# A change to a kernel

A Trainium2 kernel in raw Bass. Each change is traced through the code before it is run; then its result is given, and at the end why.

## The inputs

From the reference program:

~~~python
kernel_name = 'mk_xattn_ffn_d1_seqx_r8_5f9640'
~~~

The reference program's inputs, by name, type and shape:

~~~text
x: float32 [64, 128, 128]
ctx_768: float32 [64, 77, 96]
L0_xattn_W_d2v: float32 [128, 96]
L0_xattn_b_d2v: float32 [128]
L0_xattn_W_img: float32 [128, 128]
L0_xattn_b_img: float32 [128]
L0_xattn_W_txt: float32 [128, 128]
L0_xattn_b_txt: float32 [128]
L0_xattn_W_att0: float32 [64, 128]
L0_xattn_b_att0: float32 [64]
L0_xattn_W_att1: float32 [64, 128]
L0_xattn_b_att1: float32 [64]
L0_xattn_W_f1: float32 [512, 256]
L0_xattn_b_f1: float32 [512]
L0_xattn_W_f2: float32 [128, 512]
L0_xattn_b_f2: float32 [128]
L0_ffn_router_w: float32 [8, 128]
L0_ffn_W1: float32 [8, 128, 512]
L0_ffn_b1: float32 [8, 512]
L0_ffn_W2: float32 [8, 512, 128]
L0_ffn_b2: float32 [8, 128]
~~~

## The kernel

This version passes the check below. Parts that the changes do not touch are left out, as marked.

~~~python
from contextlib import ExitStack
import numpy as np
import concourse.bass as bass
from concourse import mybir
F32 = mybir.dt.float32
BF16 = mybir.dt.bfloat16
I32 = mybir.dt.int32
I16 = mybir.dt.int16
ALU = mybir.AluOpType
ACT = mybir.ActivationFunctionType
AX = mybir.AxisListType.X
P = 128
B = 64
S = 128
E = 128
CT = 77
DC = 96
KV = 64
FF = 512
NC = FF // P
NX = 8
T = B * S
GB = 4
G = B // GB
GT = GB * S
GC = GB * CT
CP = 112
CJ = B * CT // CP
CAP = int(np.ceil(T / NX * 1.25))
NT = T // P + NX
USED = NT - 1
RING = 12
DEPTH = 4
LAG = 10
HS = G // 2
SC = 16
NQ = CJ // 4
QC = 4 * CP
NP = 4
PC = B * CT // NP
XP = 8
OWN = (0, 3, 6)
AG = 5
GR = 4
XW = E + 2
MAGIC = 12582912.0
EPS = 1e-5
LEVELS = 7
HALF = 4 ** LEVELS
HT = 16
FAR = 32768
WIDTHS = (DC, E, E, E, E, NC * 2 * E, FF)
COUNTS = (E * DC, E * E, E * E, KV * E, KV * E, FF * 2 * E, E * FF)
D2V, IMG, TXT, ATT0, ATT1, F1, F2 = range(7)
NSMALL = 7 + NC + 3
Q_CTX, Q_VIS, Q_IMG, Q_X, Q_CAT, Q_H = range(6)
def wait(eng, sem, value):
    if not isinstance(value, int) or value > 0:
        eng.wait_ge(sem, value)
def wait_alone(eng, sem, value, passed):
    if not isinstance(value, int) or value > 0:
        eng.wait_ge(sem, value)
        eng.sem_inc(passed, 1)
def for_loop(eng, start, end, body):
    with eng.Fori(start, end) as i:
        body(i)
class Chain:
    def __init__(self, eng, sem):
        self.eng, self.sem, self.base, self.count = eng, sem, 0, 0
    def link(self, ins):
        ins.then_inc(self.sem, 1)
        self.count += 1
    def join(self):
        self.eng.wait_ge(self.sem, self.base + self.count)
    def loop(self, start, end, per, body):
        first = self.base + self.count
        with self.eng.Fori(start, end) as i:
            self.base, self.count = (i - start) * per + first, 0
            body(i)
            assert self.count == per, self.count
        self.base, self.count = first + (end - start) * per, 0
def xattn_moe(nc, x, ctx_in, weights, biases, router_w, W1, b1, W2, b2, out):
    rows = nc.dram_tensor("token_rows", (T, XW), F32).ap()
    with ExitStack() as stack:
        def sb(name, shape, dtype=F32):
            return stack.enter_context(nc.sbuf_tensor(name, shape, dtype))
        def sem(name):
            return stack.enter_context(nc.semaphore(name))
        psum = stack.enter_context(nc.psum_tensor("psum", [P, 8, 512], F32))
# ... lines 90 to 110 left out
        attT = sb("attT", [P, 2, 2, KV], BF16)
        f1T = sb("f1T", [P, 2, FF], BF16)
        f2T = sb("f2T", [P, NC, E], BF16)
        small_w = sb("small_w", [NX + NX * NC, E])
# ... lines 115 to 146 left out
        def take(n):
            at[0] += n
            return keys[:, at[0] - n:at[0]]
        fused0 = [take(GT) for _ in range(GR)]
        fused1 = [take(GT) for _ in range(GR)]
        kT = [[take(GC) for _ in range(GR)] for _ in range(2)]
        ktok = [[take(GB * P)[0:CT + 1, :] for _ in range(n)] for n in (2, GR)]
        qb_f = qb[:, :].bitcast(F32)
        prob = [[qb_f[:, (2 * l + n) * GC:(2 * l + n + 1) * GC].rearrange("p (b c) -> p b c", b=GB)
                 for n in range(2)] for l in range(2)]
        probT = [sb(f"probT{l}", [CT + 1, GT]) for l in range(2)]
# ... lines 158 to 167 left out
        def route(n):
            return big[:, n * 512:(n + 1) * 512]
# ... lines 170 to 174 left out
        def take_f(n):
            cut[0] += n
            return xqT_f[:, cut[0] - n:cut[0]]
# ... lines 178 to 223 left out
        s_tr = sem("transposed")
        s_trc = sem("transposed_copied")
        s_trd = sem("transposed_copied_vector")
        s_mm = sem("linear_done")
# ... lines 228 to 312 left out
        WOFF = [sum(WIDTHS[:k]) for k in range(7)]
        def wslice(t, k):
            return t[0:KV if k in (ATT0, ATT1) else P, WOFF[k]:WOFF[k] + WIDTHS[k]]
        def bank(n, width=512, rows_=P):
            return psum[0:rows_, n, 0:width]
        def bank_b(n):
            return psum[:, n, :].bitcast(BF16)
        def c4(i):
            return bass.ds(i * GC, GC)
        def g4(i):
            return bass.ds(i * GT, GT)
        def attention_steps(loop, step):
            for t in range(GR - 1):
                step(t, t, t)
            loop(1, G // GR, lambda r: [step(r * GR + (n - 1), (n - 1) % GR, G - 2) for n in range(GR)])
            for t in range(G - 1, G + 3):
                step(t, t % GR, t)
        def hidden_steps(loop, step):
            for t in range(-1, 5):
                step(t, t % 2, t)
            loop(0, (G - 6) // 2, lambda r: [step(r * 2 + (5 + n), (5 + n) % 2, G - 2) for n in range(2)])
            for t in range(G - 1, G + 4):
                step(t, t % 2, t)
# ... lines 336 to 376 left out
        def _(pool):
# ... lines 378 to 391 left out
            for m in (ident, ident_b):
                pool.affine_select(out=m[:, :], in_=m[:, :], compare_op=ALU.not_equal, fill=1.0, base=0,
                                   pattern=[[-1, P]], channel_multiplier=1).then_inc(s_const, 1)
            pool.affine_select(out=not_before_b[:, :], in_=not_before_b[:, :], compare_op=ALU.is_gt, fill=-1.0, base=0,
                               pattern=[[1, P]], channel_multiplier=-1).then_inc(s_const, 1)
            for d in range(-(P // NX) + 1, P // NX):
                pool.affine_select(out=same_expert[:, :], in_=same_expert[:, :], compare_op=ALU.not_equal, fill=1.0,
                                   base=NX * d, pattern=[[-1, P]], channel_multiplier=1).then_inc(s_cc, 1)
                pool.wait_ge(s_cc, 5 + d + P // NX)
# ... lines 401 to 412 left out
            pool.iota(tile_no[:, :], pattern=[[1, NT]], base=0, channel_multiplier=0,
                      allow_small_or_imprecise_dtypes=True).then_inc(s_const, 1)
            pool.iota(tile_no_b[:, :], pattern=[[1, NT]], base=0, channel_multiplier=0,
                      allow_small_or_imprecise_dtypes=True).then_inc(s_const, 1)
            pool.iota(row_no_b[:, :], pattern=[[1, P]], base=0, channel_multiplier=0,
                      allow_small_or_imprecise_dtypes=True).then_inc(s_const, 1)
            pool.iota(part_no[:, :], pattern=[[0, 1]], base=0, channel_multiplier=1,
                      allow_small_or_imprecise_dtypes=True).then_inc(s_const, 1)
            pool.iota(turn_no[:, :], pattern=[[1, B]], base=1, channel_multiplier=0,
                      allow_small_or_imprecise_dtypes=True).then_inc(s_const, 1)
            pool.wait_ge(s_mmc, 2 * NQ + 2)
            v = feat[:, :].rearrange("p (b a c) -> p b a c", b=B, a=CT // 11)
            so_far = qb_f[:, 4 * GC:4 * GC + B * 11].rearrange("p (b c) -> p b c", b=B)
            parts = [v[:, :, a, :] for a in range(CT // 11)] + [so_far[:, :, c] for c in range(1, 11)]
            for n, new in enumerate(parts[1:]):
# ... lines 428 to 432 left out
            def norm(l, i, n):
                pool.wait_ge(s_r[l], i + 1)
                pr = prob[l][n % 2]
                pool.tensor_tensor(pr, pr, arec[:, l, :].unsqueeze(2).to_broadcast([P, GB, CT]), ALU.mult
                                   ).then_inc(s_p[l], 1)
            def residual(i):
                xr = xall[:, bass.ds(i * GB, GB), 0:E]
                pool.tensor_tensor(xr, xr, bf2[:, :].unsqueeze(1).to_broadcast([P, GB, E]), ALU.add).then_inc(s_res, 1)
            def step(t, n, last):
                if last < G:
                    norm(0, t, n)
                if 2 <= last < G + 2:
                    norm(1, t - 2, n + 2)
                if last < G:
                    residual(t)
            pool.wait_ge(s_small, 16 * NSMALL)
# ... lines 449 to 458 left out
            def gather(a):
                n = a % RING
                wait(pool, s_prep, a - RING + 1)
                pool.indirect_dma_start(xg[n], None, rows, bass.IndirectOffsetOnAxis(ap=src_of[:, a:a + 1], axis=0)
                                        ).then_inc(s_g[n], 16)
            def scatter(a):
                n = a % RING
                pool.wait_ge(s_y, a + 1)
                pool.indirect_dma_start(out_rows, bass.IndirectOffsetOnAxis(ap=dst_of[:, a:a + 1], axis=0), y[n], None,
                                        bounds_check=T - 1, oob_is_err=False).then_inc(s_o[n], 16)
# ... lines 469 to 476 left out
        def _(act):
            def linear(src_bank, dst, k, b):
                return act.activation(dst, src_bank, ACT.Identity, bias=bcol[:, b:b + 1], scale=scale[:, k:k + 1])
# ... lines 480 to 484 left out
            def scale_up(dst, src, k, done):
                act.activation(dst, src, ACT.Identity, bias=magic[0:dst.shape[0], :],
                               scale=inv[0:dst.shape[0], k:k + 1]).then_inc(done, 1)
            act.wait_ge(s_const, 15)
            act.activation(warm[:, :], magic[0:1, :], ACT.Identity, scale=0.0)
# ... lines 490 to 497 left out
            act.copy(attT[:, :, :, :], bank_b(0)[:, 3 * P:4 * P].rearrange("p (l k) -> p l k", l=2)
                     .unsqueeze(2).to_broadcast([P, 2, 2, KV])).then_inc(s_wT, 1)
            for k in range(NQ):
                act.wait_ge(s_tr, k + 1)
                act.copy(qa[0:DC, QC * k:QC * k + QC], bank_b(3 + k % 2)[0:DC, 0:QC]).then_inc(s_trc, 1)
            def linears(first, k):
                for n in range(NQ):
                    act.wait_ge(s_mm, first + n + 1)
                    linear(bank(5 + (first + n) % 2, QC), feat[:, QC * n:QC * n + QC], k, k).then_inc(s_mmc, 1)
# ... lines 507 to 509 left out
            act.wait_ge(s_wtr, 2)
            act.copy(f1T[:, :, :], bank_b(1).rearrange("p (h f) -> p h f", h=2)).then_inc(s_wT, 1)
            act.wait_ge(s_wtr, 3)
            act.copy(f2T[:, :, :], bank_b(2)[:, 0:FF].rearrange("p (c d) -> p c d", c=NC)).then_inc(s_wT, 1)
            act.wait_ge(s_wtr, 4)
            act.copy(small_wT[:, :], bank(7, NX + NX * NC)).then_inc(s_wT, 1)
            act.copy(rw_wide[:, P - NX:P], psum[:, 7, 0:NX]).then_inc(s_rw, 1)
            act.wait_ge(s_var, 1)
            act.activation(tmp[:, 3, :], tmp[:, 2, :], ACT.Sqrt).then_inc(s_std, 1)
            def normalise(n):
                act.wait_ge(s_rs0, 2)
                for t in range(n * XP, (n + 1) * XP):
                    m = act.activation(xn[:, t, :], xall[:, t, 0:E], ACT.Identity, bias=tmp[:, 0, t:t + 1],
                                       scale=xall[:, t, E + 1:E + 2])
                m.then_inc(s_xn, 1)
            for n in range(3):
                normalise(n)
            act.wait_ge(s_inv, Q_VIS + 1)
            for n in range(NP):
                scale_up(scaled[:, PC * n:PC * n + PC], feat[:, PC * n:PC * n + PC], Q_VIS, s_fs)
            act.wait_ge(s_sc, 2)
            linears(NQ, IMG)
            for n in range(3, AG):
                normalise(n)
            act.wait_ge(s_inv, Q_IMG + 1)
            for n in range(NP):
                scale_up(scaled[:, PC * n:PC * n + PC], feat[:, PC * n:PC * n + PC], Q_IMG, s_fs)
            def scale_tokens(k, done):
                act.wait_ge(s_inv, k + 1)
                w = T // XP
                for n in range(XP):
                    if n not in OWN:
                        scale_up(big[:, w * n:w * n + w], big[:, w * n:w * n + w], k, done)
            act.activation(warm[:, :], magic[0:1, :], ACT.Exp, scale=0.0)
            scale_tokens(Q_X, s_xs)
            w = T // XP
            for n in range(XP // 2):
                act.wait_ge(s_tr, NQ + n + 1)
                act.copy(xqT[:, w * n:w * n + w], bank_b(n)).then_inc(s_trc, 1)
            act.sem_inc(s_pt[0], 1)
            act.sem_inc(s_pt[1], 1)
            def operands(i, n):
                act.wait_ge(s_fmm, i + 1)
                wait(act, s_up[0], i - (GR - 2))
                linear(bank(0), fused0[n % GR], TXT, TXT).then_inc(s_f, 1)
                for l in range(2):
                    act.wait_ge(s_kmm[l], i + 1)
                    wait(act, s_smm[l], i - (GR - 1))
                    linear(bank(1 + l, GC), kT[l][n % GR], ATT0 + l, ATT0 + l).then_inc(s_k[l], 1)
            def key_tokens(i, n):
                act.wait_ge(s_kt, i + 1)
                for l in range(2):
                    wait(act, s_av[l], i - (GR - 2) if l else i)
                    v = bank(7, GB * P, CT).rearrange("p (b l k) -> p b l k", b=GB, l=2)[:, :, l:l + 1, :]
                    m = act.activation(ktok[l][n % (GR if l else 2)][0:CT, :].rearrange("p (b a k) -> p b a k", b=GB, a=2),
                                       v.to_broadcast([CT, GB, 2, KV]), ACT.Copy,
                                       scale=scale[0:CT, ATT0 + l:ATT0 + l + 1])
                m.then_inc(s_ktc, 1)
            def exp(l, i, n):
                act.wait_ge(s_sub[l], i + 2)
                pr = prob[l][n % 2]
                act.activation(pr, pr, ACT.Exp, scale=float(E) ** -0.5).then_inc(s_e[l], 1)
            def probs_out(l, i):
                act.wait_ge(s_t[l], i + 2)
                act.wait_ge(s_av[l], i + 1)
                act.copy(probT[l][0:CT, :], bank(3 + l, 512, CT)).then_inc(s_pt[l], 1)
            def step(t, n, last):
                if 1 <= last < G + 1:
                    probs_out(0, t - 1)
                if last < G:
                    exp(0, t, n)
                if 3 <= last:
                    probs_out(1, t - 3)
                if 2 <= last < G + 2:
                    exp(1, t - 2, n + 2)
                if last < G - 1:
                    operands(t + 1, n + 1)
                if last < G:
                    key_tokens(t, n)
            act.wait_ge(s_sc, 4)
            act.wait_ge(s_p1, 2)
            operands(0, 0)
            attention_steps(lambda a, b, body: for_loop(act, a, b, body), step)
            scale_tokens(Q_CAT, s_cs)
            with act.Fori(0, G // 2) as r:
                for n in range(2):
                    for pair in range(2):
                        act.wait_ge(s_h, (r * 2 + n) * 2 + (pair + 1))
                        act.copy(hint[pair][:, bass.ds(r * 2 + n, 1), :, :].rearrange("p g c n -> p (g c) n"),
                                 psum[:, 4 * n + 2 * pair:4 * n + 2 * pair + 2, :]).then_inc(s_hcp, 1)
            act.wait_ge(s_sc, 6)
            def relu(h, c):
                products = hint[c // 2][:, 2 * h:2 * h + 2, c % 2, :]
                act.activation(u[h % 2][:, c, :].rearrange("p (g n) -> p g n", g=2), products, ACT.Relu,
                               bias=h_bias[:, c:c + 1], scale=h_scale[:, :]).then_inc(s_relu, 1)
            def sqrt2(k):
                act.wait_ge(s_var2, k + 1)
                act.activation(tmp[:, 3, 0:SC], tmp[:, 2, 0:SC], ACT.Sqrt).then_inc(s_std2, 1)
            def x1T_out(i):
                act.wait_ge(s_x2t, i + 1)
                wait(act, s_lt, i - 1)
                act.copy(xsT[i % 2], bank(2 + i % 2)).then_inc(s_x2c, 1)
            for h in range(-1, HS + 1):
                if h + 1 < HS:
                    wait(act, s_hq, h)
                    relu(h + 1, 0)
                    relu(h + 1, 1)
                if h >= 1:
                    x1T_out(2 * h - 2)
                    if h % 2 == 1 and h >= 3:
                        sqrt2((h - 3) // 2)
                if h + 1 < HS:
                    relu(h + 1, 2)
                    relu(h + 1, 3)
                if h >= 1:
                    x1T_out(2 * h - 1)
            act.wait_ge(s_lt, G)
            act.copy(route(9), bank(4)).then_inc(s_ltc, 1)
            sqrt2(B // SC - 1)
            act.wait_ge(s_d, 1)
            act.activation(route(0), route(0), ACT.Exp).then_inc(s_ex, 1)
            for i in range(B // HT):
                act.wait_ge(s_ht, i + 1)
                act.activation(hot_tile[:, i * HT:(i + 1) * HT, 0, :], hot[:, i * HT:(i + 1) * HT, :], ACT.Copy,
                               scale=part_no[:, :]).then_inc(s_hp, 1)
            def gathered_out(a, n):
                act.wait_ge(s_gt, a + 1)
                wait(act, s_l1, a - (DEPTH - 1))
                act.copy(gT[n % DEPTH], bank(n % 2, P)).then_inc(s_gc, 1)
            def hidden_out(a, n):
                act.wait_ge(s_l1, a + 1)
                wait(act, s_l2, a - (DEPTH - 1))
                for c in range(NC - 1):
                    m = act.activation(hT[n % DEPTH][:, P * c:P * c + P], bank(2 + n % 2)[:, P * c:P * c + P],
                                       ACT.Relu, bias=b1_now[n % DEPTH][:, c:c + 1])
                m.then_inc(s_hc, 1)
            gathered_out(0, 0)
            gathered_out(1, 1)
            for a in range(RING):
                gathered_out(a + 2, a + 2)
                hidden_out(a, a)
            with act.Fori(1, NT // RING - 1) as r:
                for n in range(RING):
                    gathered_out(r * RING + (n + 2), n + 2)
                    hidden_out(r * RING + n, n)
            for a in range(NT - RING, USED):
                if a + 2 < USED:
                    gathered_out(a + 2, a + 2)
                hidden_out(a, a)
        @block.tensor
        def _(pe):
            pe.sem_inc(s_trc, 2)
            pe.sem_inc(s_mmc, 2)
            def spread_max(k):
                pe.wait_ge(s_amax, k + 1)
                pe.transpose(psum[0:1, 7, 0:P], amax[:, k:k + 1], ident[:, :]).then_inc(s_grow, 1)
                pe.wait_ge(s_gm, k + 1)
                pe.matmul(psum[:, 7, P + k:P + k + 1], ones[0:1, :], gmax[0:1, k:k + 1],
                          start=True, stop=True).then_inc(s_gcol, 1)
            pe.wait_ge(s_const, 15)
            spread_max(Q_CTX)
            pe.wait_ge(s_wsum, 7)
            pe.matmul(bank(6, 7), ones[:, :], wsum[:, :], start=True, stop=True).then_inc(s_wtot, 1)
            pe.wait_ge(s_wq, 5)
            for k in (D2V, IMG, TXT):
                pe.transpose(bank_b(0)[0:WIDTHS[k], P * k:P * k + P], wslice(wq, k), ident_b[:, :])
            pe.transpose(bank_b(0)[:, 3 * P:3 * P + KV], wslice(wq, ATT0), ident_b[0:KV, 0:KV])
            pe.transpose(bank_b(0)[:, 3 * P + KV:4 * P], wslice(wq, ATT1), ident_b[0:KV, 0:KV]).then_inc(s_wtr, 1)
            cq = ctx_q.rearrange("p (j d) -> p j d", j=CJ)
            for k in range(NQ):
                pe.wait_ge(s_trc, k + 1)
                pe.wait_ge(s_cq, (4 * k + 3) * NP // CJ + 1)
                for j in range(4):
                    m = pe.transpose(bank_b(3 + k % 2)[0:DC, CP * j:CP * j + CP], cq[:, 4 * k + j, :],
                                     ident_b[0:CP, 0:CP])
                m.then_inc(s_tr, 1)
            pe.wait_ge(s_wq, 7)
            f1q = wslice(wq, F1).rearrange("p (c h i) -> p c h i", c=NC, h=2)
            for c in range(NC):
                for h in range(2):
                    m = pe.transpose(bank_b(1)[:, h * FF + c * P:h * FF + c * P + P], f1q[:, c, h, :], ident_b[:, :])
            m.then_inc(s_wtr, 1)
            f2q = wslice(wq, F2).rearrange("p (c i) -> p c i", c=NC)
            for c in range(NC):
                m = pe.transpose(bank_b(2)[:, c * P:c * P + P], f2q[:, c, :], ident_b[:, :])
            m.then_inc(s_wtr, 1)
            pe.wait_ge(s_small, 16 * NSMALL)
            pe.wait_ge(s_inv, Q_CTX + 1)
            pe.wait_ge(s_rwm, 1)
            pe.transpose(bank(7, NX + NX * NC), small_w[:, :], ident[0:NX + NX * NC, 0:NX + NX * NC]).then_inc(s_wtr, 1)
            def linears(first, w, src, pieces=None):
                for n in range(NQ):
                    pe.wait_ge(s_mmc, first + n + 1)
                    if pieces is not None:
                        pe.wait_ge(pieces, (QC * n + QC - 1) // PC + 1)
                    pe.matmul(bank(5 + (first + n) % 2, QC), w, src[:, QC * n:QC * n + QC],
                              start=True, stop=True).then_inc(s_mm, 1)
            pe.wait_ge(s_wT, 3)
            pe.wait_ge(s_trc, NQ + 2)
            linears(0, wT[0:DC, 0:P], qa[0:DC, :])
            pe.wait_ge(s_wT, 6)
            pe.wait_ge(s_rw, 1)
            spread_max(Q_VIS)
            linears(NQ, wT[:, P:2 * P], qb, s_vq)
            spread_max(Q_IMG)
            spread_max(Q_X)
            pe.wait_ge(s_trc, NQ + 2)
            pe.wait_ge(s_mmc, 2 * NQ + 2)
            w = T // XP
            for n in range(XP):
                pe.wait_ge(s_xq, n + 1)
                for j in range(B // XP):
                    m = pe.transpose(bank_b(n)[:, P * j:P * j + P], tok_b[:, w * n + P * j:w * n + P * j + P],
                                     ident_b[:, :])
                m.then_inc(s_tr, 1)
            for l in range(2):
                pe.sem_inc(s_av[l], 1)
                pe.sem_inc(s_t[l], 1)
            def project(i):
                wait(pe, s_f, i)
                pe.matmul(bank(0), wT[:, 2 * P:3 * P], xqT[:, g4(i)], start=True, stop=True).then_inc(s_fmm, 1)
            def keys_product(l, i):
                wait(pe, s_sub[l], i + 1 if l == 0 else i - 1)
                wait(pe, s_k[l], i)
                pe.matmul(bank(1 + l, GC), attT[:, l, :, :].rearrange("p a k -> p (a k)"), qa[:, c4(i)],
                          start=True, stop=True).then_inc(s_kmm[l], 1)
            def key_tokens_product(i, n):
                wait(pe, s_ktc, i)
                for b in range(GB):
                    m = pe.matmul(bank(7, GB * P, CT)[:, P * b:P * b + P].rearrange("p (l k) -> p l k", l=2),
                                  qa[:, bass.ds(i * GC + CT * b, CT)], attT[:, :, 0, :], start=True, stop=True)
                m.then_inc(s_kt, 1)
            def scores(l, i, n, keys_read):
                pe.wait_ge(s_f if l == 0 else s_up[0], i + 1 + l)
                pe.wait_ge(s_k[l], keys_read)
                src = fused1 if l else fused0
                for b in range(GB):
                    m = pe.matmul(bank(1 + l)[:, CT * b:CT * b + CT], src[n % GR][:, P * b:P * b + P],
                                  kT[l][n % GR][:, CT * b:CT * b + CT], start=True, stop=True)
                m.then_inc(s_smm[l], 1)
            def turn(l, i, n):
                pe.wait_ge(s_p[l], i + 1)
                pe.wait_ge(s_pt[l], i + 1)
                for b in range(GB):
                    m = pe.transpose(bank(3 + l, 512, CT)[:, P * b:P * b + P], prob[l][n % 2][:, b, :], ident[:, :])
                m.then_inc(s_t[l], 1)
            def attend(l, i, n):
                pe.wait_ge(s_pt[l], i + 2)
                pe.wait_ge(s_ktc, i + 1)
                pe.wait_ge(s_up[l], i + 1)
                for b in range(GB):
                    m = pe.matmul(bank(5 + l)[:, P * b:P * b + P],
                                  ktok[l][n % (GR if l else 2)][:, P * b:P * b + P],
                                  probT[l][:, P * b:P * b + P], start=True, stop=True)
                m.then_inc(s_av[l], 1)
            def step(t, n, last):
                if last < G:
                    scores(0, t, n, t + 1)
                if 2 <= last < G + 2:
                    scores(1, t - 2, n + 2, t + 1 if last < G else G)
                if 1 <= last < G + 1:
                    turn(0, t - 1, n + 1)
                if 3 <= last:
                    turn(1, t - 3, n + 1)
                if last < G - 1:
                    project(t + 1)
                    keys_product(0, t + 1)
                if 1 <= last < G + 1:
                    attend(0, t - 1, n - 1)
                if last < G - 1:
                    keys_product(1, t + 1)
                if 3 <= last:
                    attend(1, t - 3, n - 3)
                if last < G:
                    key_tokens_product(t, n)
            pe.wait_ge(s_trd, XP // 2)
            pe.wait_ge(s_trc, NQ + 2 + XP // 2)
            pe.wait_ge(s_iq, NP)
            pe.wait_ge(s_p1, 2)
            pe.wait_ge(s_ktb, 16 * (2 + GR))
            keys_product(0, 0)
            keys_product(1, 0)
            project(0)
            attention_steps(lambda a, b, body: for_loop(pe, a, b, body), step)
            spread_max(Q_CAT)
            def hidden(i, c, b):
                pe.matmul(bank(b), f1T[:, 0, P * c:P * c + P], tok_b[:, g4(i)], start=True, stop=False)
                return pe.matmul(bank(b).rearrange("p (b s) -> p b s", b=GB), f1T[:, 1, P * c:P * c + P],
                                 avg_q[:, bass.ds(i * GB, GB)].unsqueeze(2).to_broadcast([P, GB, S]),
                                 start=False, stop=True)
            pe.sem_inc(s_hcp, 4)
            def hidden_chunks(i, n, r):
                if n == 0:
                    pe.wait_ge(s_catq, r + 2)
                for pair in range(2):
                    pe.wait_ge(s_hcp, i * 2 + (pair + 1))
                    hidden(i, 2 * pair, 4 * n + 2 * pair)
                    hidden(i, 2 * pair + 1, 4 * n + 2 * pair + 1).then_inc(s_h, 1)
            with pe.Fori(0, G // 2) as r:
                for n in range(2):
                    hidden_chunks(r * 2 + n, n, r)
            spread_max(Q_H)
            def out_product(i):
                pe.wait_ge(s_hq, i // 2 + 1)
                wait(pe, s_x1, i - 1)
                for b in range(GB):
                    at = (i % 2) * GT + P * b
                    for c in range(NC):
                        m = pe.matmul(bank(i % 2)[:, P * b:P * b + P], hq[i // 2 % 2][:, c, at:at + P], f2T[:, c, :],
                                      start=(c == 0), stop=(c == NC - 1))
                m.then_inc(s_f2, 1)
            def turn_x1(i):
                pe.wait_ge(s_x1, i + 1)
                wait(pe, s_x2c, i - 1)
                for b in range(GB):
                    m = pe.transpose(bank(2 + i % 2)[:, P * b:P * b + P], xall[:, i * GB + b, 0:E], ident[:, :])
                m.then_inc(s_x2t, 1)
            def logits(i):
                pe.wait_ge(s_x2c, i + 1)
                pe.matmul(bank(4), rw_wide[:, P - NX - NX * i:2 * P - NX - NX * i], xsT[i % 2], start=i == 0,
                          stop=i == G - 1).then_inc(s_lt, 1)
            pe.wait_ge(s_rw, 1)
            for i in range(G + 2):
                if i < G:
                    out_product(i)
                if 1 <= i <= G:
                    turn_x1(i - 1)
                if i >= 2:
                    logits(i - 2)
            pe.wait_ge(s_ltc, 1)
            for b in range(GB):
                m = pe.transpose(bank(5)[:, P * b:P * b + P], route(9)[:, P * b:P * b + P], ident[:, :])
            m.then_inc(s_lg, 1)
            pe.wait_ge(s_v, 1)
            for n in range(4):
                m = pe.transpose(bank(0)[:, P * n:P * n + P], route(2)[:, P * n:P * n + P], ident[:, :])
            m.then_inc(s_vt, 1)
            with pe.Fori(0, 2 * LEVELS) as k:
                pe.wait_ge(s_cnt, k + 1)
                pe.matmul(bank(1, 3), same_expert[:, :], cnt[:, :], start=True, stop=True).then_inc(s_cnt2, 1)
            pe.wait_ge(s_thr, 1)
            pe.transpose(psum[0:1, 2, 0:P], thr[:, :], ident[:, :]).then_inc(s_thr_r, 1)
            pe.wait_ge(s_thr_c, 1)
            pe.matmul(bank(3, NX), ones[0:1, :], t64[0][0:1, 0:NX], start=True, stop=True).then_inc(s_thr_s, 1)
            above, ties, final = (tok_b[:, n * 512:(n + 1) * 512] for n in range(3))
            pe.wait_ge(s_ms, 1)
            pe.matmul(bank(4), ones_b[:, :], above, start=True, stop=True)
            pe.matmul(bank(5), ones_b[:, :], ties, start=True, stop=True)
            pe.matmul(bank(6), not_before_b[:, :], ties, start=True, stop=True).then_inc(s_ps, 1)
            pe.wait_ge(s_ms, 2)
            pe.matmul(bank(0), ones_b[:, :], final, start=True, stop=True)
            pe.matmul(bank(1), not_before_b[:, :], final, start=True, stop=True).then_inc(s_ps, 1)
            def place(i):
                pe.wait_ge(s_hr, i + 1)
                pe.wait_ge(s_hp, i + 1)
                pe.wait_ge(s_hu, i + 1)
                rows_, tiles = hot_row[:, i * HT:(i + 1) * HT, :], hot_tile[:, i * HT:(i + 1) * HT, :, :]
                for t in range(HT):
                    m = pe.matmul(bank(2, 2 * NT), rows_[:, t, :], tiles[:, t, :, :].rearrange("p a c -> p (a c)"),
                                  start=i == 0 and t == 0, stop=i == B // HT - 1 and t == HT - 1)
                m.then_inc(s_inv_mm, 1)
            for i in range(B // HT):
                place(i)
            pe.wait_ge(s_idx, 3)
            pe.wait_ge(s_moe, 16 * 10)
            def turn_rows(a, n):
                pe.wait_ge(s_prep, a + 1)
                wait(pe, s_gc, a - 1)
                pe.transpose(bank(n % 2, P), gn[n % DEPTH], ident[:, :]).then_inc(s_gt, 1)
            def layer1(a, n):
                pe.wait_ge(s_gc, a + 1)
                wait(pe, s_hc, a - 1)
                wait(pe, s_hd, a - 1)
                for c in range(NC):
                    dst = bank(2 + n % 2)[:, P * c:P * c + P] if c < NC - 1 else bank(6 + n % 2, P)
                    m = pe.matmul(dst, w1_now[n % DEPTH][:, P * c:P * c + P], gT[n % DEPTH], start=True, stop=True)
                m.then_inc(s_l1, 1)
            def layer2(a, n):
                e = pe.value_load(expert_of[0:1, bass.ds(a, 1)], min_val=0, max_val=NX - 1)
                pe.wait_ge(s_hc, a + 1)
                pe.wait_ge(s_hd, a + 1)
                wait(pe, s_y, a - 1)
                for c in range(NC):
                    m = pe.matmul(bank(4 + n % 2, E), hT[n % DEPTH][:, P * c:P * c + P],
                                  w2s[:, bass.ds(e, 1), c, :].rearrange("p e d -> p (e d)"),
                                  start=(c == 0), stop=(c == NC - 1))
                m.then_inc(s_l2, 1)
            turn_rows(0, 0)
            turn_rows(1, 1)
            for a in range(RING):
                turn_rows(a + 2, a + 2)
                layer1(a, a)
                if a >= 2:
                    layer2(a - 2, a - 2)
            with pe.Fori(1, NT // RING - 1) as r:
                for n in range(RING):
                    turn_rows(r * RING + (n + 2), n + 2)
                    layer1(r * RING + n, n)
                    layer2(r * RING + (n - 2), n - 2)
            for a in range(NT - RING, USED + 2):
                if a + 2 < USED:
                    turn_rows(a + 2, a + 2)
                if a < USED:
                    layer1(a, a)
                layer2(a - 2, a - 2)
        @block.vector
        def _(dve):
            ch = Chain(dve, s_dve)
            def do(ins):
                ch.link(ins)
                ch.join()
            def global_scale(k, uses, meanwhile=(None, None)):
                if meanwhile[0]:
                    meanwhile[0]()
                dve.wait_ge(s_grow, k + 1)
                dve.tensor_reduce(gmax[0:1, k:k + 1], psum[0:1, 7, 0:P], AX, ALU.max).then_inc(s_gm, 1)
                if meanwhile[1]:
                    meanwhile[1]()
                dve.wait_ge(s_gcol, k + 1)
                do(dve.tensor_scalar(iscale[:, k:k + 1], psum[:, 7, P + k:P + k + 1], 1e-8, 1.0 / 127.0,
                                     ALU.max, ALU.mult))
                dve.reciprocal(inv[:, k:k + 1], iscale[:, k:k + 1]).then_inc(s_inv, 1)
                for w in uses:
                    ins = dve.tensor_tensor(scale[:, w:w + 1], ws[:, w:w + 1], iscale[:, k:k + 1], ALU.mult)
                    if w == uses[-1]:
                        ins.then_inc(s_sc, 1)
            def layer_norm_steps(st, mean, n, ready, count, done):
                me, m2e, mo, m2o = (st[:, :, j] for j in (1, 2, 4, 5))
                a, b_, v = tmp[:, 0, 0:n], tmp[:, 1, 0:n], tmp[:, 2, 0:n]
                def sums():
                    dve.wait_ge(ready, count)
                    ch.link(dve.tensor_tensor(a, me, mo, ALU.add))
                    ch.link(dve.tensor_tensor(b_, me, mo, ALU.subtract))
                    ch.link(dve.tensor_tensor(v, m2e, m2o, ALU.add))
                def square():
                    ch.join()
                    dve.tensor_scalar(mean, a, 0.5, None, ALU.mult).then_inc(s_mean, 1)
                    ch.link(dve.tensor_tensor(b_, b_, b_, ALU.mult))
                def combine():
                    ch.join()
                    ch.link(dve.scalar_tensor_tensor(v, b_, float(E) / 4, v, ALU.mult, ALU.add))
                def finish():
                    ch.join()
                    dve.tensor_scalar(v, v, 1.0 / E, EPS, ALU.mult, ALU.add).then_inc(done, 1)
                return sums, square, combine, finish
            w = CJ * DC // NP
            dve.wait_ge(s_const, 13)
            for n in range(NP):
                dve.wait_ge(s_ctx[n], 16)
                ch.link(dve.tensor_reduce(part[0:CP, 0, n:n + 1], ctx_raw[0:CP, w * n:w * n + w], AX, ALU.max,
                                          apply_absolute_value=True))
            ch.join()
            dve.tensor_reduce(amax[0:CP, Q_CTX:Q_CTX + 1], part[0:CP, 0, 0:NP], AX, ALU.max).then_inc(s_amax, 1)
            def weight_sums(which):
                dve.wait_ge(s_w, 16 * 7)
                for k in which:
                    rows_ = KV if k in (ATT0, ATT1) else P
                    dve.tensor_reduce(wsum[0:rows_, k:k + 1], wslice(wraw, k), AX, ALU.add,
                                      apply_absolute_value=True).then_inc(s_wsum, 1)
            def ctx_magic_off(n):
                dve.wait_ge(s_fs, n + 1)
                dve.tensor_scalar(ctx_q[:, w * n:w * n + w], ctx_raw[0:CP, w * n:w * n + w], MAGIC, None, ALU.subtract
                                  ).then_inc(s_cq, 1)
            global_scale(Q_CTX, [], (None, lambda: weight_sums(range(F1))))
            weight_sums((F1, F2))
            ctx_magic_off(0)
            dve.wait_ge(s_wtot, 1)
            do(dve.tensor_tensor(ws[:, :], bank(6, 7), inv_counts[:, :], ALU.mult))
            do(dve.tensor_scalar(ws[:, :], ws[:, :], 1e-5, None, ALU.max))
            dve.tensor_tensor(scale[:, D2V:D2V + 1], ws[:, D2V:D2V + 1], iscale[:, Q_CTX:Q_CTX + 1], ALU.mult
                              ).then_inc(s_sc, 1)
            ch.link(dve.tensor_scalar(wlim[:, 0, :], ws[:, :], 0.5, None, ALU.mult))
            do(dve.tensor_scalar(wlim[:, 1, :], ws[:, :], -0.5, None, ALU.mult))
            def ternary(which):
                for k in which:
                    rows_ = KV if k in (ATT0, ATT1) else P
                    ch.link(dve.tensor_scalar(wslice(wneg, k), wslice(wraw, k), wlim[0:rows_, 1, k:k + 1], None,
                                              ALU.is_lt))
                ch.join()
                for k in which:
                    rows_ = KV if k in (ATT0, ATT1) else P
                    dve.scalar_tensor_tensor(wslice(wq, k), wslice(wraw, k), wlim[0:rows_, 0, k:k + 1], wslice(wneg, k),
                                             ALU.is_gt, ALU.subtract).then_inc(s_wq, 1)
            ternary(range(F1))
            for n in range(1, NP):
                ctx_magic_off(n)
            ternary((F1, F2))
            dve.wait_ge(s_small, 16 * NSMALL)
            do(dve.tensor_reduce(rw_mean[:, 0:1], small_w[0:NX, :], AX, ALU.add))
            do(dve.tensor_scalar(rw_mean[:, 1:2], rw_mean[:, 0:1], 1.0 / E, None, ALU.mult))
            dve.tensor_scalar(small_w[0:NX, :], small_w[0:NX, :], rw_mean[:, 1:2], None, ALU.subtract).then_inc(s_rwm, 1)
            for n in range(XP):
                dve.wait_ge(s_x[n], 16)
                for t in range(B // XP * n, B // XP * (n + 1)):
                    m = dve.bn_stats(stats[:, t, :], xall[:, t, 0:E])
            m.then_inc(s_bn0, 1)
            for small in layer_norm_steps(stats[:, :, :], xall[:, :, E], B, s_bn0, 1, s_var):
                small()
            def less_mean(n):
                t = slice(n * 2 * GB, (n + 1) * 2 * GB)
                ch.link(dve.tensor_tensor(xn[:, t, :], xall[:, t, 0:E], xall[:, t, E:E + 1].to_broadcast([P, 2 * GB, E]),
                                          ALU.subtract))
            def over_deviation(n):
                t = slice(n * 2 * GB, (n + 1) * 2 * GB)
                ch.link(dve.tensor_tensor(xn[:, t, :], xn[:, t, :],
                                          xall[:, t, E + 1:E + 2].to_broadcast([P, 2 * GB, E]), ALU.mult))
            def maxima(first, pieces=range(NP)):
                for n in pieces:
                    dve.wait_ge(s_mmc, first + 2 + -(-PC * (n + 1) // QC))
                    ch.link(dve.tensor_reduce(part[:, 0, n:n + 1], feat[:, PC * n:PC * n + PC], AX, ALU.max,
                                              apply_absolute_value=True))
                ch.join()
            def take_magic_off(dst, first, done, meanwhile=()):
                for n in range(NP):
                    if n < len(meanwhile):
                        meanwhile[n]()
                    dve.wait_ge(s_fs, first + n + 1)
                    dve.tensor_scalar(dst[:, PC * n:PC * n + PC], scaled[:, PC * n:PC * n + PC], MAGIC, None,
                                      ALU.subtract).then_inc(done, 1)
# ... lines 1029 to 1042 left out
            def ln_max(n, lo, hi):
                ch.link(dve.tensor_reduce(part[:, 1, n:n + 1], big[:, lo * T // XP:hi * T // XP], AX, ALU.max,
                                          apply_absolute_value=True))
            ln_max(0, AG, XP)
            maxima(NQ)
            dve.tensor_reduce(amax[:, Q_IMG:Q_IMG + 1], part[:, 0, 0:NP], AX, ALU.max).then_inc(s_amax, 1)
            dve.wait_ge(s_xn, 3)
# ... lines 1050 to 1056 left out
            def quantise_tokens(k, scaled_, done):
                w, waits = T // XP, 0
                for n in range(XP):
                    v = big[:, w * n:w * n + w]
                    if n in OWN:
                        dve.wait_ge(s_inv, k + 1)
                        do(dve.tensor_scalar(v, v, inv[:, k:k + 1], MAGIC, ALU.mult, ALU.add))
                    else:
                        waits += 1
                        dve.wait_ge(scaled_, waits)
                    dve.tensor_scalar(tok_b[:, w * n:w * n + w], v, MAGIC, None, ALU.subtract).then_inc(done, 1)
            quantise_tokens(Q_X, s_xs, s_xq)
            w = T // XP
            for n in range(XP // 2, XP):
                dve.wait_ge(s_tr, NQ + n + 1)
                dve.tensor_copy(xqT[:, w * n:w * n + w], bank_b(n)).then_inc(s_trd, 1)
            for l in range(2):
                dve.sem_inc(s_sub[l], 1)
                dve.sem_inc(s_up[l], 1)
            def scores_in(l):
                return bank(1 + l, GC).rearrange("p (b c) -> p b c", b=GB)
            def maximum(l, i):
                dve.wait_ge(s_smm[l], i + 1)
                dve.tensor_reduce(amx[:, l, :], scores_in(l), AX, ALU.max).then_inc(s_mx[l], 1)
            def less_max(l, i, n):
                dve.wait_ge(s_mx[l], i + 1)
                wait(dve, s_t[l], i)
                dve.tensor_tensor(prob[l][n % 2], scores_in(l), amx[:, l, :].unsqueeze(2).to_broadcast([P, GB, CT]),
                                  ALU.subtract).then_inc(s_sub[l], 1)
            def total(l, i, n):
                dve.wait_ge(s_e[l], i + 1)
                dve.tensor_reduce(asum[:, l, :], prob[l][n % 2], AX, ALU.add).then_inc(s_sum[l], 1)
            def invert(l, i):
                dve.wait_ge(s_sum[l], i + 1)
                wait(dve, s_p[l], i)
                dve.reciprocal(arec[:, l, :], asum[:, l, :]).then_inc(s_r[l], 1)
            def update(l, i, n):
                dve.wait_ge(s_av[l], i + 2)
                dst, src = (big[:, g4(i)], fused1[n % GR]) if l else (fused1[n % GR], fused0[n % GR])
                dve.scalar_tensor_tensor(dst, bank(5 + l), 0.1, src, ALU.mult, ALU.add).then_inc(s_up[l], 1)
            def maximum_fused(i):
                dve.wait_ge(s_up[1], i + 2)
                dve.tensor_reduce(part[:, 2, bass.ds(i, 1)], big[:, g4(i)], AX, ALU.max,
                                  apply_absolute_value=True).then_inc(s_fm, 1)
            def step(t, n, last):
                first, second = last < G, 2 <= last < G + 2
                if first:
                    maximum(0, t)
                if second:
                    maximum(1, t - 2)
                if first:
                    less_max(0, t, n)
                if second:
                    less_max(1, t - 2, n + 2)
                if first:
                    total(0, t, n)
                if second:
                    total(1, t - 2, n + 2)
                if first:
                    invert(0, t)
                if second:
                    invert(1, t - 2)
                if 1 <= last < G + 1:
                    update(0, t - 1, n - 1)
                if 3 <= last:
                    update(1, t - 3, n - 3)
                    maximum_fused(t - 3)
            attention_steps(lambda a, b, body: for_loop(dve, a, b, body), step)
            dve.wait_ge(s_avg, CT // 11 - 1 + 10)
            do(dve.tensor_scalar(avg[:, :], avg[:, :], 1.0 / CT, None, ALU.mult))
            ch.link(dve.tensor_reduce(part[:, 3, 0:1], avg[:, :], AX, ALU.max, apply_absolute_value=True))
            dve.wait_ge(s_fm, G)
            ch.join()
# ... lines 1130 to 1161 left out
            def quantise_hidden(h):
                dve.wait_ge(s_relu, (h + 1) * NC)
                wait(dve, s_f2, 2 * h - 2)
                dve.tensor_scalar(hq[h % 2], u[h % 2], MAGIC, MAGIC, ALU.add, ALU.subtract).then_inc(s_hq, 1)
            def x1(i):
                xr = xall[:, i * GB:(i + 1) * GB, 0:E]
                dve.wait_ge(s_f2, i + 1)
                dve.scalar_tensor_tensor(xr, bank(i % 2).rearrange("p (b d) -> p b d", b=GB), scale[:, F2:F2 + 1],
                                         xr, ALU.mult, ALU.add).then_inc(s_x1, 1)
            small = []
            def half_statistics(i):
                dve.wait_ge(s_x1, i + 1)
                for b in range(GB):
                    if small:
                        small.pop(0)()
                    m = dve.bn_stats(stats[:, i * GB + b, :], xall[:, i * GB + b, 0:E])
                m.then_inc(s_bn, 1)
            def statistics(k):
                t = slice(k * SC, (k + 1) * SC)
                return layer_norm_steps(stats[:, t, :], xall[:, t, E], SC, s_bn, (k + 1) * (SC // GB), s_var2)
            def inverse_deviation(k):
                dve.wait_ge(s_std2, k + 1)
                dve.wait_ge(s_mean, k + 2)
                dve.reciprocal(xall[:, k * SC:(k + 1) * SC, E + 1], tmp[:, 3, 0:SC]).then_inc(s_rs, 1)
# ... lines 1186 to 1201 left out
            def v3(ap):
                return ap.rearrange("p (t e) -> p t e", e=NX)
            def over_e(ap):
                return ap.unsqueeze(2).to_broadcast([P, B, NX])
            def over_t(ap):
                return ap.unsqueeze(1).to_broadcast([P, B, NX])
            def by_group(ap):
                return ap.rearrange("p (g b) -> p g b", b=GB)
# ... lines 1210 to 1248 left out
            def search(n):
                ch.link(dve.memset(thr[:, :], 0.0))
                do(dve.tensor_copy(cand[:, :], steps[:, 0, 3:6]))
                level(0, n * LEVELS + 1)
                ch.loop(0, (LEVELS - 1) // 3, 4 * 3,
                        lambda r: [level(r * 3 + k, r * 3 + (k + n * LEVELS + 1)) for k in (1, 2, 3)])
                do(dve.tensor_scalar(half[:, n:n + 1], thr[:, :], 1.0 / HALF, None, ALU.mult))
# ... lines 1256 to 1266 left out
            def et(ap):
                return ap.rearrange("p (e t) -> p t e", e=NX)
            ch.link(dve.tensor_tensor(et(above), v3(route(2)), over_t(thr8[:, :]), ALU.is_gt))
            do(dve.tensor_tensor(v3(route(0)), v3(route(2)), over_t(thr8[:, :]), ALU.is_equal))
            dve.tensor_tensor(et(ties), v3(route(0)), v3(route(1)), ALU.mult).then_inc(s_ms, 1)
            def earlier(columns, rows_, full):
                do(dve.tensor_tensor_scan(full, seg[:, :], columns, 0.0, ALU.mult, ALU.add))
                do(dve.tensor_tensor(v3(route(7)), et(full), et(rows_), ALU.add))
            dve.wait_ge(s_ps, 1)
# ... lines 1276 to 1305 left out
            def one_hots(i):
                t = slice(i * HT, (i + 1) * HT)
                dve.tensor_tensor(hot[:, t, :], tile_no_b[:, :].unsqueeze(1).to_broadcast([P, HT, NT]),
                                  t64[4][:, t].unsqueeze(2).to_broadcast([P, HT, NT]), ALU.is_equal).then_inc(s_ht, 1)
                dve.tensor_tensor(hot_row[:, t, :], row_no_b[:, :].unsqueeze(1).to_broadcast([P, HT, P]),
                                  t64[5][:, t].unsqueeze(2).to_broadcast([P, HT, P]), ALU.is_equal).then_inc(s_hr, 1)
# ... lines 1312 to 1342 left out
            def hidden_out(a, n):
                dve.wait_ge(s_l1, a + 1)
                wait(dve, s_l2, a - (DEPTH - 1))
                c = NC - 1
                dve.tensor_scalar(hT[n % DEPTH][:, P * c:P * c + P], bank(6 + n % 2, P),
                                  b1_now[n % DEPTH][:, c:c + 1], 0.0, ALU.add, ALU.max).then_inc(s_hd, 1)
            def result(a, n):
                dve.wait_ge(s_l2, a + 1)
                dve.tensor_tensor(y[n % RING], bank(4 + n % 2, E), y[n % RING], ALU.add).then_inc(s_y, 1)
# ... lines 1352 to 1358 left out
            def body(r):
                for n in range(RING):
                    prepare(r * RING + (n + 3), n + 3, (r + ((n + 3) // RING + 1)) * 16)
                    hidden_out(r * RING + n, n)
                    result(r * RING + (n - 2), n - 2)
# ... lines 1364 to 1370 left out
_WEIGHTS = ["d2v", "img", "txt", "att0", "att1", "f1", "f2"]
def kernel(**inputs):
# ... lines 1373 to 1376 left out
    def given(name):
        a = np.ascontiguousarray(inputs[name])
        arrays[f"in_{name}"] = a
        return nc.dram_tensor(f"in_{name}", a.shape, mybir.dt.from_np(a.dtype), kind="ExternalInput").ap()
# ... lines 1381 to 1383 left out
    out = nc.dram_tensor("out_0", (B, S, E), F32, kind="ExternalOutput").ap()
# ... lines 1385 to 1388 left out
~~~

## The check

Each version is built for the chip and then run in the instruction-level simulator with its race detector on. The run must end, and the outputs must be finite and agree with the reference within bounds. A version can fail by a data race, a semaphore race, a deadlock, NaN or inf, wrong values, a read of memory that it has not written, or a refusal by the build. The simulator fills memory that was never written with NaN and refuses most reads of bytes that still belong to an earlier tile.

## Change 1, to the kernel above

~~~diff
--- before.py
+++ after.py
@@ -711,8 +711,12 @@
             pe.wait_ge(s_rw, 1)
             spread_max(Q_VIS)
             linears(NQ, wT[:, P:2 * P], qb, s_vq)
+            def keep_busy(n, columns):
+                for _ in range(n):
+                    pe.matmul(columns, f1T[:, 0, 0:P], f1T[:, 0, 0:columns.shape[-1]], start=True, stop=True)
             spread_max(Q_IMG)
             spread_max(Q_X)
+            keep_busy(4, bank(3))
             pe.wait_ge(s_trc, NQ + 2)
             pe.wait_ge(s_mmc, 2 * NQ + 2)
             w = T // XP
@@ -722,6 +726,8 @@
                     m = pe.transpose(bank_b(n)[:, P * j:P * j + P], tok_b[:, w * n + P * j:w * n + P * j + P],
                                      ident_b[:, :])
                 m.then_inc(s_tr, 1)
+            pe.wait_ge(s_trc, NQ + 2 + 1)
+            keep_busy(4, bank(0))
             for l in range(2):
                 pe.sem_inc(s_av[l], 1)
                 pe.sem_inc(s_t[l], 1)
@@ -739,6 +745,8 @@
                     m = pe.matmul(bank(7, GB * P, CT)[:, P * b:P * b + P].rearrange("p (l k) -> p l k", l=2),
                                   qa[:, bass.ds(i * GC + CT * b, CT)], attT[:, :, 0, :], start=True, stop=True)
                 m.then_inc(s_kt, 1)
+            def fill(n):
+                keep_busy(n, bank(6))
             def scores(l, i, n, keys_read):
                 pe.wait_ge(s_f if l == 0 else s_up[0], i + 1 + l)
                 pe.wait_ge(s_k[l], keys_read)
@@ -763,17 +771,25 @@
                                   probT[l][:, P * b:P * b + P], start=True, stop=True)
                 m.then_inc(s_av[l], 1)
             def step(t, n, last):
+                if last < GR - 1:
+                    fill(3)
                 if last < G:
                     scores(0, t, n, t + 1)
                 if 2 <= last < G + 2:
                     scores(1, t - 2, n + 2, t + 1 if last < G else G)
+                if 1 <= last < GR - 1:
+                    fill(3)
                 if 1 <= last < G + 1:
                     turn(0, t - 1, n + 1)
                 if 3 <= last:
                     turn(1, t - 3, n + 1)
+                if last < GR - 1:
+                    fill(2)
                 if last < G - 1:
                     project(t + 1)
                     keys_product(0, t + 1)
+                if 1 <= last < GR - 1:
+                    fill(2)
                 if 1 <= last < G + 1:
                     attend(0, t - 1, n - 1)
                 if last < G - 1:
@@ -790,8 +806,11 @@
             keys_product(0, 0)
             keys_product(1, 0)
             project(0)
+            fill(3)
             attention_steps(lambda a, b, body: for_loop(pe, a, b, body), step)
+            keep_busy(5, bank(0))
             spread_max(Q_CAT)
+            keep_busy(10, bank(0))
             def hidden(i, c, b):
                 pe.matmul(bank(b), f1T[:, 0, P * c:P * c + P], tok_b[:, g4(i)], start=True, stop=False)
                 return pe.matmul(bank(b).rearrange("p (b s) -> p b s", b=GB), f1T[:, 1, P * c:P * c + P],
@@ -809,6 +828,7 @@
                 for n in range(2):
                     hidden_chunks(r * 2 + n, n, r)
             spread_max(Q_H)
+            keep_busy(17, bank(0))
             def out_product(i):
                 pe.wait_ge(s_hq, i // 2 + 1)
                 wait(pe, s_x1, i - 1)
~~~

### Trace

1. The diff, hunk by hunk; every addition is on the TensorE stream.
- Hunk 1: defines `keep_busy(n, columns)`, n matmuls reading `f1T[:, 0, 0:P]` and `f1T[:, 0, 0:512]` into a whole bank with `start=True, stop=True`, no semaphore; adds `keep_busy(4, bank(3))` after `spread_max(Q_X)`.
- Hunk 2: after the token transposes, `pe.wait_ge(s_trc, NQ + 2 + 1)` and `keep_busy(4, bank(0))`.
- Hunk 3: defines `fill(n)`, writing bank 6.
- Hunk 4: `fill` calls inside `step`, under `last < GR - 1` or `1 <= last < GR - 1`.
- Hunk 5: `fill(3)` after `project(0)`; `keep_busy(5, bank(0))` and `keep_busy(10, bank(0))` around `spread_max(Q_CAT)`.
- Hunk 6: `keep_busy(17, bank(0))` after `spread_max(Q_H)`.

2. Constants and operands. G = 16, GR = 4, CJ = 64·77/112 = 44, NQ = 11, XP = 8. `f1T` is bf16 [128, 2, 512]: stationary 128×128, moving 128×512, output 512 fp32, one bank, as the Trainium skill ("PSUM — Partial Sum Buffer") allows. Is `f1T` written first? ScalarE's `act.copy(f1T[:, :, :], ...)` increments `s_wT`, and TensorE passes `pe.wait_ge(s_wT, 6)` before the first call. Four increments are printed (`attT`, `f1T`, `f2T`, `small_wT`); lines 490 to 497 are left out. `pe.wait_ge(s_wT, 3)` guards `wT`, and `f1T`, `f2T`, `small_wT` follow it in ScalarE's stream, which takes the count from 3 to 6. Any later reuse of `f1T`'s bytes is not printed; `hidden` still reads it up to the last hunk.

3. Bank 3, hunk 1. Its earlier readers are the `qa` copies from `bank_b(3 + k % 2)`, k = 0..10, each incrementing `s_trc`, which TensorE seeds with 2. `pe.wait_ge(s_trc, NQ + 2)` = 13 stands before the first `linears`, so all eleven copies are complete. The next writer is the transpose group n = 3 on the same engine, and the Trainium skill ("PSUM — Partial Sum Buffer") states that matmuls start and complete in program order. That group writes 8×128 bf16 = 2 KiB, the whole bank, and a 2-byte transpose overwrites. The filler values are gone before `s_tr` reaches NQ + 4.

4. Bank 0, hunk 2. ScalarE copies `bank_b(n)` for n = 0..3, each adding one to `s_trc`: 14, 15, 16, 17. Does 14 mean bank 0 was read? It is the first increment after 13, and comes from the n = 0 copy, on a strict FIFO engine. The copy needs `s_tr` ≥ 12, given by the first transpose group earlier in the stream, so the wait can be met. The next writer, `project(0)`, has `start=True` over all 512 columns. `wait_ge(s_trc, 14)` closes this place.

5. Bank 6 before the loop. VectorE copies `bank_b(n)` for n = 4..7 and increments `s_trd` four times; `pe.wait_ge(s_trd, XP // 2)` precedes the `fill(3)` after `project(0)`. The earlier `linears` reads of bank 6 are covered by `pe.wait_ge(s_mmc, 2 * NQ + 2)` = 24.

6. Bank 6 inside `step`. `attention_steps` calls `step(t, t, t)` for t = 0, 1, 2; the loop passes `last` = 14 and the tail 15..18. So fills occur only at t = 0, 1, 2. Bank 6 is `bank(5 + l)` with l = 1: written by `attend(1, t - 3, ...)` and read by `update(1, t - 3, ...)`, both under `3 <= last`. The first is `attend(1, 0)` at t = 3, the first step of r = 1, after every fill. Its four matmuls cover columns 0..511 on 128 partitions with `start=True`. `update(1, 0)` waits `s_av[1]` ≥ 2, the seed of 1 plus that attend. No filler overlaps a reader, and none of its values is read.

7. Bank 0 after attention. The only reader in the loop is `linear(bank(0), fused0[...])` in `operands(i)`, last at i = 15, which raises `s_f` to 16. TensorE's `scores(0, 15, ...)` at t = 15 waits `s_f` ≥ i + 1 + l = 16. Both `keep_busy(5, bank(0))` and `keep_busy(10, bank(0))` come later. In this interval ScalarE runs `scale_tokens(Q_CAT, s_cs)` on `big`, and its next bank 0 read waits on `s_h` ≥ 1. `hidden` rewrites the bank with `start=True` before its accumulating second matmul. Lines 1130 to 1161 of the VectorE stream are left out.

8. Bank 0, hunk 6. In the hidden loop ScalarE copies banks 4n + 2·pair and the next: group i = 2r + n, pair 0 of even i reads banks 0 and 1. `s_hcp` starts at 4; copy number 2i + pair + 1 raises it. The last read of bank 0 is i = 14, pair 0: copy 29, `s_hcp` = 33. What does TensorE wait on in the loop? `pe.wait_ge(s_hcp, i * 2 + (pair + 1))`, at most 32 for i = 15, pair 1, meaning 28 copies. Copy 29 is not covered by the loop's waits.

9. Does `spread_max(Q_H)` cover it? It waits `s_amax` ≥ 6, then `s_gm` ≥ 6, both from VectorE. The lines that write `amax[:, Q_H]` and increment `s_amax` the sixth time fall in the left-out lines 1130 to 1161. The printed lines narrow what that write depends on. `hint` is written only by the ScalarE copies, and the hidden scale comes from this spread: `act.wait_ge(s_sc, 6)` precedes `relu`, which uses `h_scale` and `h_bias`. TensorE waits on `s_hcp` no higher than 32 while it climbs to 36, and no printed line waits on the last four values. ScalarE has no printed pass over `hint` before `s_sc` ≥ 6, so the maximum over the hidden products is not taken in its printed lines. A maximum over all of `hint` has to follow copy 32, hence copy 29. A maximum taken straight from PSUM would instead make VectorE a second reader of bank 0, finished before `s_amax` = 6. The printed lines do not settle which holds.

10. What protected bank 0 before? `out_product(0)` waits `s_hq` ≥ 1, which follows `s_relu` ≥ 4 on ScalarE, after all copies. The fillers stand ahead of that wait, so they rest on the waits of `spread_max(Q_H)` alone. ScalarE and VectorE reading one bank together would collide, as the Trainium skill ("PSUM — Partial Sum Buffer") warns, so with one copy per bank pair and `s_hcp` incremented past its starting 4 by ScalarE alone, a reduce over `hint` in SBUF fits the printed counts.

11. Values after hunk 6. `out_product(0)` writes four 128-column groups in bank 0, each opened by `start=(c == 0)` and finished before the next opens, so filler values are overwritten. `x1(0)` reads after `s_f2` ≥ 1. No semaphore count changes anywhere, and the single new wait is satisfiable by step 4.

12. Weighing. Operands are legal, no filler result reaches a reader, and steps 3 to 7 each close on a printed wait. The riskiest new access is `keep_busy(17, bank(0))` against copy 29; the line that would close it is `pe.wait_ge(s_amax, k + 1)` in `spread_max(Q_H)`, provided the sixth increment follows the copies into `hint`, which the printed data flow suggests but does not show. No fault is established by printed lines; the one possible fault is a bank 0 race. The version is expected to pass.

Verdict before the run: it passes the check (chance of passing: 80 in 100).

### Result

The version passed the check. It also gave the right result on a Trainium2 chip.

## Why change 1 passed

A near version failed with a data race:

~~~text
PsumBankConflict: PSUM bank conflict (core 0): Activation READ(psum) and the earlier PE WRITE(psum) both use PSUM bank 1, partitions 0-31, and nothing orders them: the earlier instruction is PE instruction #180 and engine Activation is only synchronized with PE instructions through #168.
Prior Instruction I-2123 :  PE Matmult out=[dt.float32@psum_set+824:[[4096, 128], [1, 200]]] in=[dt.bfloat16@f1T_set:[[1024, 128], [1, 200]], dt.bfloat16@f1T_set:[[1024, 128], [1, 128]]] start_tensor_calc=True stop_tensor_calc=True tile_size=(128, 128) tile_position=(0, 0) 
[cut]
~~~

From that version to this one:

~~~diff
--- before.py
+++ after.py
@@ -747,5 +747,5 @@
                 m.then_inc(s_kt, 1)
             def fill(n):
-                keep_busy(n, bank(1)[:, GC + 4:512])
+                keep_busy(n, bank(6))
             def scores(l, i, n, keys_read):
                 pe.wait_ge(s_f if l == 0 else s_up[0], i + 1 + l)
@@ -773,5 +773,5 @@
             def step(t, n, last):
                 if last < GR - 1:
-                    fill(6)
+                    fill(3)
                 if last < G:
                     scores(0, t, n, t + 1)
@@ -779,5 +779,5 @@
                     scores(1, t - 2, n + 2, t + 1 if last < G else G)
                 if 1 <= last < GR - 1:
-                    fill(6)
+                    fill(3)
                 if 1 <= last < G + 1:
                     turn(0, t - 1, n + 1)
@@ -785,10 +785,10 @@
                     turn(1, t - 3, n + 1)
                 if last < GR - 1:
-                    fill(4)
+                    fill(2)
                 if last < G - 1:
                     project(t + 1)
                     keys_product(0, t + 1)
                 if 1 <= last < GR - 1:
-                    fill(4)
+                    fill(2)
                 if 1 <= last < G + 1:
                     attend(0, t - 1, n - 1)
@@ -807,5 +807,5 @@
             keys_product(1, 0)
             project(0)
-            fill(6)
+            fill(3)
             attention_steps(lambda a, b, body: for_loop(pe, a, b, body), step)
             keep_busy(5, bank(0))
~~~

Every filler matmul writes a PSUM bank that no other engine touches at that moment, and a `start=True` matmul or a transpose overwrites it before any read. The most exposed choice is the bank for `fill`. Bank 6 is free: `pe.wait_ge(s_trd, XP // 2)` covers VectorE's last copy from it, fills stop at t = 2 (`last < GR - 1`), and `attend(1, ...)` and `update(1, ...)` start at `3 <= last`.

The near version aimed `fill` at `bank(1)[:, GC + 4:512]`: columns 312 to 511, 200 wide, matching `psum_set+824` (512 + 312) and `[1, 200]` in I-2123. These columns are disjoint from the 308 that ScalarE reads in `operands` through `bank(1 + l, GC)`. The rule comes from the message and from the Trainium skill ("PSUM — Partial Sum Buffer"): two engines in one bank × quadrant collide whatever the columns. The cut message does not name the reader; it is likely `operands(0, 0)`, whose bank 1 read waits only for `s_fmm` and `s_kmm[0]`, raised before the fill after `project(0)`. The message calls the write "earlier", which is the order of that run only. In the passing kernel, `scores` writes bank 1 only after `pe.wait_ge(s_k[l], keys_read)`; the fill had no such wait.

The trace in hindsight. Steps 5 and 6 decided it: bank 6 has no reader between `s_trd` = 4 and t = 3. Step 2 took the `s_wT` count of 3 from the printed `pe.wait_ge(s_wT, 3)`; two of the three increments behind it are in left-out lines. Step 7 left VectorE's unprinted lines open for bank 0. Steps 9 and 10 rested on the unprinted sixth `s_amax` increment and an inference from data flow. The race detector's pass settles that doubt for the simulator: `keep_busy(17, bank(0))` is ordered after copy 29, likely through `pe.wait_ge(s_amax, k + 1)`, and the passing version lacks that fault. The right result on the chip shows that the run made there was correct.

To carry over. When filler matmuls are added to keep TensorE busy, list for each target bank every ScalarE and VectorE access that can overlap them, by bank × quadrant rather than by column, and find the wait that separates them. Unused columns of a bank that another engine is reading are not free space.
